# A change to a kernel

A Trainium2 kernel in Tile for eight cores. Each change is traced through the code before it is run; then its result is given, and at the end why.

## The inputs

From the reference program:

~~~python
kernel_name = 'mk_macaron_d1_jaxref_r2_1cf9a4'
~~~

The reference program's inputs, by name, type and shape, before any split over the cores:

~~~text
L0_attn_x: bfloat16 [4, 2048, 512]
L0_attn_ln_w: bfloat16 [512]
L0_attn_ln_b: bfloat16 [512]
L0_attn_W_in: bfloat16 [2048, 512]
L0_attn_W_conv: bfloat16 [1024, 4]
L0_attn_b_conv: bfloat16 [1024]
L0_attn_W_xproj: bfloat16 [64, 1024]
L0_attn_W_dt: bfloat16 [1024, 32]
L0_attn_b_dt: bfloat16 [1024]
L0_attn_A_log: bfloat16 [1024, 16]
L0_attn_D_skip: bfloat16 [1024]
L0_attn_W_out: bfloat16 [512, 1024]
L0_ffn_W_r: bfloat16 [512, 512]
L0_ffn_W_k: bfloat16 [512, 512]
L0_ffn_W_v: bfloat16 [512, 512]
L0_ffn_mu_r: bfloat16 [512]
L0_ffn_mu_k: bfloat16 [512]
~~~

## The kernel

This version passes the check below.

~~~python
import numpy as np
import concourse.bass as bass
from concourse import mybir
from concourse.libnrt import (
    PhysicalAddress,
    get_dma_mask_from_physical,
    logical_to_physical_core_id,
)
BF = mybir.dt.bfloat16
F32 = mybir.dt.float32
ALU = mybir.AluOpType
ACT = mybir.ActivationFunctionType
POOL = mybir.EngineType.Pool
SP = mybir.EngineType.SP
P = 128
L = 2048
D = 512
TS = [256, 512, 512, 512, 256]
NCH = len(TS)
OFF = [sum(TS[:c]) for c in range(NCH)]
TM = max(TS)
HM = TM // 2
N = 16
EPS = 1e-5
GRP = 4
NG = N // GRP
def input_shard_spec():
    b = ("core_a", "core_b")
    return {
        "L0_attn_x": (b, None, None),
        "L0_attn_W_conv": ("hbm", None),
        "L0_attn_b_conv": ("hbm",),
        "L0_attn_W_xproj": (None, "hbm"),
        "L0_attn_W_dt": ("hbm", None),
        "L0_attn_b_dt": ("hbm",),
        "L0_attn_A_log": ("hbm", None),
        "L0_attn_D_skip": ("hbm",),
    }
def _narrow(mask, n):
    out = 0
    for i in range(16):
        if mask >> i & 1 and n:
            out |= 1 << i
            n -= 1
    return out
def _phys(logical):
    return logical_to_physical_core_id(logical)
class Arm:
    def __init__(self, arm):
        self.arm = arm
        self.rank = arm.logical % 8
        self.base = arm.logical - self.rank
        self.h = self.rank % 2
        self.b = self.rank // 2
    def phys(self, rank):
        return PhysicalAddress.from_phys(_phys(self.base + rank), node_id=self.arm.node_id_4)
    def mask(self, src, dst, n):
        s, d = _phys(self.base + src), _phys(self.base + dst)
        if s == d:
            return _narrow(0xFFFF, n)
        return _narrow(get_dma_mask_from_physical(s, d), n)
    def dst(self, rank, n):
        pa = self.phys(rank)
        return dict(pid=pa.pnc, routing_id=pa.rid, dma_engine_mask=self.mask(self.rank, rank, n))
def kernel(tc, ins, outs):
    nc = tc.nc
    from contextlib import ExitStack
    with ExitStack() as st:
        K(tc, nc, ins, outs, st).run()
DG = (P + 1) * GRP
NE = 8
AHEAD_A = 5
AHEAD_X = 3
LAG = 5
class K:
    def __init__(self, tc, nc, ins, outs, st):
        self.tc, self.nc, self.ins, self.out, self.st = tc, nc, ins, outs[0], st
        self.x1r, self.fr, self.xts = {}, {}, {}
    def run(self):
        tc, nc, st = self.tc, self.nc, self.st
        self.W = st.enter_context(tc.tile_pool(name="w", bufs=1))
        self.S = st.enter_context(tc.tile_pool(name="s", bufs=2))
        self.PS = st.enter_context(tc.tile_pool(name="ps", bufs=2, space=bass.MemoryType.PSUM))
        self.DR = st.enter_context(tc.tile_pool(name="dr", bufs=2, space=bass.MemoryType.DRAM))
        W = self.W
        self.xn_all = [W.tile([P, 2, 4 * HM], BF, name=f"xn_all{c}") for c in range(2)]
        self.dbl_in = [W.tile([P, TM // P, 64], F32, name=f"dbl_in{c}") for c in range(3)]
        self.y_all = [W.tile([P, 2, 4 * HM], BF, name=f"y_all{c}") for c in range(2)]
        self.halo_in = [W.tile([P, 4], BF, name=f"halo_in{c}") for c in range(NCH + 1)]
        self.obuf = self.DR.tile([8, NCH, P, HM // P, D], BF, name="obuf", bufs=1)
        nc.gpsimd.memset(self.halo_in[0][:], 0.0)
        shared = [t[:] for t in self.xn_all + self.dbl_in + self.y_all + self.halo_in]
        shared.append(self.obuf[:])
        with tc.collective(replica_groups=[list(range(8))], shared_outs=shared, sems=5 * NCH) as cc:
            self.cc = cc
            with tc.manual_schedule():
                self.body()
    def sem(self, kind, c):
        return self.cc.sems["xdyho".index(kind) * NCH + c]
    def wk(self, shape, dtype, name="wk"):
        return self.PS.tile(shape, dtype, name=name, tag="wk", bufs=3)
    def setup(self):
        nc, W, S, ins = self.nc, self.W, self.S, self.ins
        pid = nc.sync.partition_id()
        h = pid % 2
        self.h = h
        self.load_x(0)
        hx = S.tile([P, D], BF, name="hx", tag="xb_b", bufs=2)
        x = ins["L0_attn_x"]
        nc.sync.dma_start(out=hx[0:1, :], in_=x[0][TS[0] // 2 - 1:TS[0] // 2, :])
        def nat(src, shape, eng):
            t = S.tile(shape, BF, name="nat", tag="hh", bufs=4)
            eng.dma_start(out=t[:], in_=src)
            return t
        def sq(key):
            return ins[key][:].rearrange("(j p) c -> p j c", p=P)
        def raw(name, key, n, eng):
            t = W.tile([P, n], BF, name=name + "_b")
            eng.dma_start(out=t[:], in_=ins[key][:].rearrange("(k p) -> p k", p=P))
            return t
        muk_b = raw("muk", "L0_ffn_mu_k", 4, nc.scalar)
        natk = nat(sq("L0_ffn_W_k"), [P, 4, D], nc.scalar)
        mur_b = raw("mur", "L0_ffn_mu_r", 4, nc.scalar)
        natr = nat(sq("L0_ffn_W_r"), [P, 4, D], nc.sync)
        tab = np.zeros((8, P, 1), np.float32)
        for r in range(8):
            tab[r, :, 0] = r % 2
        tab = nc.inline_tensor(tab, name="half_masks")
        hm = W.tile([P, 1], F32, name="hm")
        nc.sync.dma_start(out=hm[:], in_=tab[bass.ds(pid, 1)].squeeze(0))
        for c in range(1, NCH):
            nc.sync.dma_start(out=hx[c:c + 1, :], in_=x[0][bass.ds(h * (TS[c] // 2) + OFF[c] - 1, 1), :])
        lnw_b = raw("lnw", "L0_attn_ln_w", 4, nc.scalar)
        lnb_b = raw("lnb", "L0_attn_ln_b", 4, nc.scalar)
        wcb = W.tile([P, 4, 4], BF, name="wcb")
        nc.scalar.dma_start(out=wcb[:], in_=ins["L0_attn_W_conv"][:].rearrange("(k p) j -> p k j", p=P))
        bconv_b = raw("bconv", "L0_attn_b_conv", 4, nc.scalar)
        natx = S.tile([P, D], BF, name="natx", tag="u", bufs=2)
        wx = ins["L0_attn_W_xproj"]
        nc.sync.dma_start(out=natx[0:32, :], in_=wx[0:32, :])
        nc.sync.dma_start(out=natx[32:48, :], in_=wx[48:64, :])
        nc.sync.dma_start(out=natx[48:64, :], in_=wx[32:48, :])
        natd = W.tile([P, 4, 32], BF, name="natd")
        nc.scalar.dma_start(out=natd[:], in_=ins["L0_attn_W_dt"][:].rearrange("(k p) r -> p k r", p=P))
        alb = W.tile([P, 4, N], BF, name="alb")
        nc.sync.dma_start(out=alb[:], in_=ins["L0_attn_A_log"][:].rearrange("(k p) n -> p k n", p=P))
        bdt_b = raw("bdt", "L0_attn_b_dt", 4, nc.scalar)
        dsk_b = raw("dsk", "L0_attn_D_skip", 4, nc.scalar)
        ident32 = S.tile([P, P], F32, name="ident32", bufs=1, tag="x2")
        nc.gpsimd.memset(ident32[:], 0.0)
        nc.gpsimd.affine_select(out=ident32[:], in_=ident32[:], compare_op=ALU.not_equal, fill=1.0,
                                base=0, pattern=[[-1, P]], channel_multiplier=1)
        self.ident = W.tile([P, P], BF, name="ident")
        nc.gpsimd.tensor_copy(self.ident[:], ident32[:])
        self.state = W.tile([P, 4, N], F32, name="state")
        nc.gpsimd.memset(self.state[:], 0.0)
        self.mhalf = W.tile([P, 2], F32, name="mhalf")
        nc.gpsimd.memset(self.mhalf[:], -0.5)
        self.carry = W.tile([P, 4, 3], BF, name="carry")
        nc.gpsimd.memset(self.carry[:], 0.0)
        xt = self.xts[0]
        nb = TS[0] // 2 // P
        self.xb0 = []
        for i in range(nb):
            self.xb0.append(list(self.norm(xt[:, i, :], "_f"))[1])
        def f32(src, n, name):
            t = W.tile([P, n], F32, name=name)
            nc.vector.tensor_copy(t[:], src[:])
            return t
        def one_minus(src, name):
            t = W.tile([P, 4], F32, name=name)
            nc.vector.tensor_scalar(out=t[:], in0=src[:], scalar1=-1.0, scalar2=1.0, op0=ALU.mult, op1=ALU.add)
            return t
        muk = f32(muk_b, 4, "muk")
        muk1 = one_minus(muk, "muk1")
        mur = f32(mur_b, 4, "mur")
        mur1 = one_minus(mur, "mur1")
        self.nev = 0
        def evac(out, in_, scale=None, eng=None):
            self.nev += 1
            e = eng or ("a" if self.nev % 2 else "v")
            if e == "a":
                if scale is None:
                    nc.scalar.copy(out=out, in_=in_)
                else:
                    nc.scalar.activation(out, in_, ACT.Identity, scale=scale)
            else:
                if scale is None:
                    nc.vector.tensor_copy(out, in_)
                else:
                    nc.vector.tensor_scalar(out=out, in0=in_, scalar1=scale, scalar2=None, op0=ALU.mult)
        def transpose_in(natt, emit):
            for k in range(4):
                ps = self.wk([P, 4 * P], BF)
                for j in range(4):
                    nc.tensor.transpose(out=ps[:, j * P:(j + 1) * P], in_=natt[:, j, k * P:(k + 1) * P],
                                        identity=self.ident[:])
                emit(k, ps)
        self.wrm, self.wrp, self.wkm, self.wkp, self.wv = (
            W.tile([P, 4, D], BF, name=n) for n in ("wrm", "wrp", "wkm", "wkp", "wv"))
        def two(dm, dp, m, m1):
            def emit(k, ps):
                evac(dm[:, k, :], ps[:], m[:, k:k + 1], "a")
                evac(dp[:, k, :], ps[:], m1[:, k:k + 1], "v")
            return emit
        transpose_in(natk, two(self.wkm, self.wkp, muk, muk1))
        natv = nat(sq("L0_ffn_W_v"), [P, 4, D], nc.sync)
        self.halo = W.tile([P, 4, NCH], BF, name="halo")
        xb8 = list(self.norm(hx[0:NCH, :], "_b", NCH))[1]
        ps = self.wk([P, 4, 8], BF)
        for k in range(4):
            nc.tensor.transpose(out=ps[:, k, 0:NCH], in_=xb8[:, k * P:(k + 1) * P], identity=self.ident[:NCH, :NCH])
        nc.vector.tensor_copy(self.halo[:], ps[:, :, 0:NCH])
        nc.vector.tensor_scalar(out=self.halo[:, :, 0], in0=self.halo[:, :, 0], scalar1=hm[:, 0:1], scalar2=None,
                                op0=ALU.mult)
        transpose_in(natr, two(self.wrm, self.wrp, mur, mur1))
        def src_in(z):
            return ins["L0_attn_W_in"][bass.ds(h * D + z * 2 * D, D), :].rearrange("(j p) c -> p j c", p=P)
        nat0 = nat(src_in(0), [P, 4, D], nc.sync)
        transpose_in(natv, lambda k, ps: evac(self.wv[:, k, :], ps[:], 0.25))
        nat1 = nat(src_in(1), [P, 4, D], nc.sync)
        lnw = f32(lnw_b, 4, "lnw")
        self.win = W.tile([P, 4, 2, D], BF, name="win")
        self.bin = W.tile([P, 2, 4], F32, name="bin")
        def rest():
            for z, natt in enumerate((nat0, nat1)):
                bps = self.PS.tile([P, 4], F32, name="bps", tag="yp", bufs=1)
                for k in range(4):
                    ps = self.wk([P, 4 * P], BF)
                    for j in range(4):
                        nc.tensor.transpose(out=ps[:, j * P:(j + 1) * P], in_=natt[:, j, k * P:(k + 1) * P],
                                            identity=self.ident[:])
                    raw_t = S.tile([P, D], BF, name="raww", tag="th_b", bufs=2)
                    nc.scalar.copy(out=raw_t[:], in_=ps[:])
                    nc.gpsimd.tensor_scalar(out=self.win[:, k, z, :], in0=raw_t[:], scalar1=lnw[:, k:k + 1],
                                            scalar2=1.0, op0=ALU.mult, op1=ALU.mult)
                    for j in range(4):
                        nc.tensor.matmul(bps[:, j:j + 1], raw_t[:, j * P:(j + 1) * P], lnb_b[:, k:k + 1],
                                         start=(k == 0 and j == 0), stop=(k == 3), skip_group_check=True)
                    yield
                nc.vector.tensor_copy(self.bin[:, z, :], bps[:])
            wc = f32(wcb[:].rearrange("p k j -> p (k j)"), 16, "wc")
            self.bconv = f32(bconv_b, 4, "bconv")
            self.convd = W.tile([P, 4, 4, P], BF, name="convd")
            for k in range(4):
                for j in range(4):
                    nc.gpsimd.tensor_scalar(out=self.convd[:, k, j, :], in0=self.ident[:],
                                            scalar1=wc[:, 4 * k + j:4 * k + j + 1],
                                            scalar2=1.0, op0=ALU.mult, op1=ALU.mult)
            yield
            self.wx = W.tile([P, 4, 64], BF, name="wx")
            ps = self.wk([P, 4, 64], BF)
            for k in range(4):
                nc.tensor.transpose(out=ps[:, k, :], in_=natx[0:64, k * P:(k + 1) * P], identity=self.ident[:64, :64])
            nc.vector.tensor_copy(self.wx[:], ps[:])
            self.wdt = W.tile([32, 4, P], BF, name="wdt")
            ps = self.wk([32, 4, P], BF)
            for k in range(4):
                nc.tensor.transpose(out=ps[:, k, :], in_=natd[:, k, :], identity=self.ident[:])
            nc.vector.tensor_copy(self.wdt[:], ps[:])
            yield
            self.A = W.tile([P, 4, N], F32, name="A")
            nc.scalar.activation(self.A[:], alb[:], ACT.Exp)
            nc.vector.tensor_scalar(out=self.A[:], in0=self.A[:], scalar1=-1.0, scalar2=None, op0=ALU.mult)
            self.bdt = f32(bdt_b, 4, "bdt")
            dsk = f32(dsk_b, 4, "dsk")
            self.dskd = W.tile([P, 4, P], BF, name="dskd")
            for k in range(4):
                nc.gpsimd.tensor_scalar(out=self.dskd[:, k, :], in0=self.ident[:], scalar1=dsk[:, k:k + 1],
                                        scalar2=1.0, op0=ALU.mult, op1=ALU.mult)
            yield
        return rest()
    def late(self):
        nc, W, S = self.nc, self.W, self.S
        self.wout = W.tile([P, 2, 4, D], BF, name="wout")
        ts = []
        for o in range(2):
            off = self.h * D if o == 0 else (1 - self.h) * D
            t = S.tile([P, 4, D], BF, name="nat", tag=("y", "x2")[o], bufs=1)
            nc.sync.dma_start(out=t[:], in_=self.ins["L0_attn_W_out"][:, bass.ds(off, D)].rearrange(
                "(j p) c -> p j c", p=P))
            ts.append(t)
        zero = S.tile([P, DG], BF, name="zero", tag="th_b", bufs=2)
        nc.gpsimd.memset(zero[:], 0.0)
        self.dz = [self.DR.tile([NG * TM // P, P * DG], BF, name=f"dz{i}", bufs=1) for i in range(2)]
        for i in (1, 0):
            nc.sync.dma_start(out=self.dz[i][:].rearrange("r (t s) -> t r s", s=DG),
                              in_=zero[:].unsqueeze(1).to_broadcast([P, NG * TM // P, DG]))
        for _ in range(4):
            yield
        for o in range(2):
            for k in range(4):
                ps = self.wk([P, D], BF)
                for j in range(4):
                    nc.tensor.transpose(out=ps[:, j * P:(j + 1) * P], in_=ts[o][:, j, k * P:(k + 1) * P],
                                        identity=self.ident[:])
                nc.scalar.copy(out=self.wout[:, o, k, :], in_=ps[:])
                yield
    def load_x(self, c):
        nc, H = self.nc, TS[c] // 2
        xt = self.S.tile([P, HM // P, D], BF, name="xt", tag="xt", bufs=1)
        src = self.ins["L0_attn_x"][0][bass.ds(self.h * H + OFF[c], H), :].rearrange("(i p) d -> p i d", p=P)
        nc.sync.dma_start(out=xt[:, 0:H // P, :], in_=src)
        self.xts[c] = xt
    def stats(self, a, who, p=P):
        nc = self.nc
        bs = self.S.tile([P, 6], F32, name="bs", tag="bs" + who, bufs=2)
        mv = self.S.tile([P, 2], F32, name="mv", tag="mv" + who, bufs=3)
        nc.vector.bn_stats(out=bs[:p, :], in_=a)
        nc.vector.bn_aggr(out=mv[:p, :], in_=bs[:p, :])
        return mv
    def norm(self, a, who, p=P):
        mv = self.stats(a, who, p)
        r = self.S.tile([P, 2], F32, name="rr", tag="rr" + who, bufs=2)
        self.nc.vector.tensor_scalar(out=r[:p, 1:2], in0=mv[:p, 1:2], scalar1=EPS, scalar2=None, op0=ALU.add)
        self.nc.gpsimd.tensor_tensor(out=r[:p, 0:1], in0=r[:p, 1:2], in1=self.mhalf[:p, 0:1], op=ALU.pow)
        yield
        xb = self.S.tile([P, D], BF, name="xb", tag="xb" + who, bufs=2)
        self.nc.vector.tensor_scalar(out=xb[:p, :], in0=a, scalar1=mv[:p, 0:1], scalar2=r[:p, 0:1],
                                     op0=ALU.subtract, op1=ALU.mult)
        yield xb[:p, :]
    def to_channels(self, src, i, dst):
        nc = self.nc
        ps = self.wk([P, 4, P], BF)
        for k in range(4):
            nc.tensor.transpose(out=ps[:, k, :], in_=src[:, k * P:(k + 1) * P], identity=self.ident[:])
        nc.scalar.copy(out=dst[:, :, i * P:(i + 1) * P], in_=ps[:])
    def ffn(self, xnT, H, fast, emit, who):
        nc, S = self.nc, self.S
        nb, mg = H // P, 512 // H
        ka = S.tile([P, 4, HM], BF, name="ka", tag="ka" + who, bufs=1)
        krs = []
        def square(m, kr):
            eng = nc.vector if fast else nc.gpsimd
            eng.tensor_tensor(out=ka[:, m:m + mg, :H], in0=kr, in1=kr, op=ALU.mult)
        for m2 in range(0, 4, mg):
            ps = self.wk([P, mg, H], F32)
            for mi in range(mg):
                m = m2 + mi
                for k in range(4):
                    nc.tensor.matmul(ps[:, mi, :], self.wkm[:, k, m * P:(m + 1) * P], xnT[:, k, 1:H + 1],
                                     start=(k == 0), stop=False)
                for k in range(4):
                    nc.tensor.matmul(ps[:, mi, :], self.wkp[:, k, m * P:(m + 1) * P], xnT[:, k, 0:H],
                                     start=False, stop=(k == 3))
                if mi % (mg // 2) == mg // 2 - 1 and mi < mg - 1:
                    yield "hold"
            kr = S.tile([P, mg * H], BF, name="kr", tag="kr" + who, bufs=1)
            kr = kr[:].rearrange("p (m t) -> p m t", m=mg)
            nc.scalar.activation(kr, ps[:], ACT.Relu)
            yield
            square(m2, kr)
        ths = []
        for i in range(nb):
            ps = self.wk([P, D], F32)
            for k in range(4):
                nc.tensor.matmul(ps[:], xnT[:, k, 1 + i * P:1 + (i + 1) * P], self.wrm[:, k, :],
                                 start=(k == 0), stop=False)
            yield "hold"
            for k in range(4):
                nc.tensor.matmul(ps[:], xnT[:, k, i * P:(i + 1) * P], self.wrp[:, k, :], start=False, stop=(k == 3))
            th = S.tile([P, D], BF, name="th", tag="th" + who, bufs=2)
            nc.scalar.activation(th[:], ps[:], ACT.Tanh, scale=0.5)
            ths.append(th)
            yield
        def block(i):
            ps = self.wk([P, D], F32)
            for k in range(4):
                nc.tensor.matmul(ps[:], ka[:, k, i * P:(i + 1) * P], self.wv[:, k, :], start=(k == 0), stop=(k == 3))
            yield "hold"
            yield "hold"
            g = S.tile([P, D], F32, name="g", tag="g" + who, bufs=2 if who == "_f" else 1)
            nc.vector.scalar_tensor_tensor(out=g[:], in0=ths[i][:], scalar=1.0, in1=ps[:], op0=ALU.add, op1=ALU.mult)
            if not fast:
                yield
            yield from emit(i, g)
        yield from self.stagger([block(i) for i in range(nb)], 2)
    def stagger(self, gens, gap):
        live, step = [], 0
        while gens or live:
            if gens and step % gap == 0:
                live.append(gens.pop(0))
            said = []
            for g in list(live):
                w = next(g, "end")
                if w == "end":
                    live.remove(g)
                else:
                    said.append(w)
            if said or gens:
                yield "hold" if "hold" in said else None
            step += 1
    def front(self, c, rest=None):
        nc, S, tc, cc = self.nc, self.S, self.tc, self.cc
        T = TS[c]
        H, nb, nt = T // 2, T // 2 // P, T // P
        fast = rest is not None
        eng = nc.vector if fast else nc.gpsimd
        xt = self.xts[c]
        xnT = S.tile([P, 4, HM + 1], BF, name="xnT", tag="xnT_f", bufs=1)
        nc.scalar.copy(out=xnT[:, :, 0:1], in_=self.halo[:, :, c:c + 1])
        def start(i):
            if c == 0:
                xb = self.xb0[i]
            else:
                norm = self.norm(xt[:, i, :], "_f")
                next(norm)
                yield
                yield
                yield
                xb = next(norm)
                yield
            self.to_channels(xb, i, xnT[:, :, 1:])
            yield
        yield from self.stagger([start(i) for i in range(nb)], 1)
        x1r = S.tile([P, HM // P, D], BF, name="x1r", tag="x1r", bufs=3)
        self.x1r[c] = x1r
        xs_flat = S.tile([P, 4 * HM], BF, name="xs_own", tag="xs_own", bufs=1)[:, :4 * H]
        xs_own = xs_flat.rearrange("p (k t) -> p k t", k=4)
        def emit(i, g):
            eng.tensor_tensor(out=g[:], in0=g[:], in1=xt[:, i, :], op=ALU.add)
            if not fast:
                yield
                yield
            mv = self.stats(g[:], "_f")
            tq = S.tile([P, 3], F32, name="tq", tag="tq", bufs=2)
            sc = S.tile([P, 6], F32, name="sc", tag="sc", bufs=2)
            nc.vector.tensor_scalar(out=tq[:, 0:1], in0=mv[:, 1:2], scalar1=EPS, scalar2=None, op0=ALU.add)
            nc.vector.reciprocal(out=tq[:, 2:3], in_=tq[:, 0:1])
            nc.vector.tensor_scalar(out=tq[:, 1:2], in0=mv[:, 1:2], scalar1=tq[:, 2:3], scalar2=EPS,
                                    op0=ALU.mult, op1=ALU.add)
            nc.gpsimd.tensor_tensor(out=sc[:, 0:2], in0=tq[:, 0:2], in1=self.mhalf[:, 0:2], op=ALU.pow)
            eng.tensor_tensor(out=sc[:, 3:4], in0=sc[:, 0:1], in1=sc[:, 1:2], op=ALU.mult)
            xb = S.tile([P, D], BF, name="xb", tag="xb_f", bufs=2)
            if fast:
                nc.vector.tensor_scalar(out=xb[:], in0=g[:], scalar1=mv[:, 0:1], scalar2=sc[:, 3:4],
                                        op0=ALU.subtract, op1=ALU.mult)
            nc.gpsimd.tensor_scalar(out=sc[:, 4:5], in0=sc[:, 0:1], scalar1=1.0, scalar2=1.0, op0=ALU.add, op1=ALU.mult)
            nc.gpsimd.tensor_scalar(out=sc[:, 5:6], in0=sc[:, 0:1], scalar1=mv[:, 0:1], scalar2=-1.0,
                                    op0=ALU.mult, op1=ALU.mult)
            if not fast:
                yield
                yield
                yield
                nc.vector.tensor_scalar(out=xb[:], in0=g[:], scalar1=mv[:, 0:1], scalar2=sc[:, 3:4],
                                        op0=ALU.subtract, op1=ALU.mult)
                yield
            self.to_channels(xb, i, xs_own)
            nc.scalar.activation(x1r[:, i, :], g[:], ACT.Identity, scale=sc[:, 4:5], bias=sc[:, 5:6])
            yield
        yield from self.ffn(xnT, H, fast, emit, "_f")
        if c + 1 < NCH:
            self.load_x(c + 1)
        yield
        xf = self.xn_all[c % 2][:, :, :4 * H]
        xa = xf.rearrange("p f (k t) -> p f k t", k=4)
        for arm in tc.SwitchCoreId([POOL], n=128):
            a = Arm(arm)
            for r in (a.rank ^ 1, a.rank):
                cc.remote_dma(xf[:, a.h], xs_flat, remote_sem=self.sem("x", c), **a.dst(r, NE))
        cc.wait_inc(self.sem("x", c), 2 * NE, acquire=[xf])
        if rest is not None:
            for _ in rest:
                pass
        for _ in range(5):
            yield
        xs = S.tile([P, 4, TM + 3], BF, name="xs", tag="xs", bufs=1)
        xc, zs, de, uT = [], [], [], []
        nc.scalar.copy(out=xs[:, :, 0:3], in_=self.carry[:])
        for m in range(4):
            ps = self.wk([P, 2, H], F32)
            for k in range(4):
                nc.tensor.matmul(ps[:], self.win[:, k, 0, m * P:(m + 1) * P], xa[:, :, k, :],
                                 start=(k == 0), stop=(k == 3))
            nc.scalar.activation(xs[:, m, 3:3 + T].rearrange("p (f t) -> p f t", f=2), ps[:], ACT.Identity,
                                 bias=self.bin[:, 0, m:m + 1])
            yield
        nc.scalar.copy(out=self.carry[:], in_=xs[:, :, T:T + 3])
        def batch(mm, act):
            pss = []
            yield "want"
            for m in range(4):
                if m == 3:
                    yield "lock"
                    act(0, pss[0])
                ps = self.wk([P, T], F32)
                mm(m, ps)
                pss.append(ps)
                if m < 2:
                    yield "lock"
            for m in range(1, 4):
                act(m, pss[m])
            yield
        def conv(m, ps):
            for j in range(4):
                nc.tensor.matmul(ps[:], self.convd[:, m, j, :], xs[:, m, j:j + T], start=(j == 0), stop=(j == 3))
        def silu_x(m, ps):
            t = S.tile([P, TM], BF, name="xc", tag="xc", bufs=6)
            nc.scalar.activation(t[:, :T], ps[:], ACT.Silu, bias=self.bconv[:, m:m + 1])
            xc.append(t[:, :T])
        yield from batch(conv, silu_x)
        ps = self.wk([P, nt, 64], F32)
        for tb in range(nt):
            for k in range(4):
                nc.tensor.matmul(ps[:, tb, :], xc[k][:, tb * P:(tb + 1) * P], self.wx[:, k, :],
                                 start=(k == 0), stop=(k == 3))
        mine = S.tile([P, TM // P, 64], F32, name="mine", tag="u", bufs=2)[:, :nt]
        nc.scalar.copy(out=mine, in_=ps[:])
        yield
        yield
        di = self.dbl_in[c % 3][:, :nt]
        for arm in tc.SwitchCoreId([POOL], n=128):
            a = Arm(arm)
            cc.remote_dma(di, mine, remote_sem=self.sem("d", c), **a.dst(a.rank ^ 1, NE))
        cc.wait_inc(self.sem("d", c), NE, acquire=[di])
        def zin(m, ps):
            for k in range(4):
                nc.tensor.matmul(ps[:].rearrange("p (f t) -> p f t", f=2), self.win[:, k, 1, m * P:(m + 1) * P],
                                 xa[:, :, k, :], start=(k == 0), stop=(k == 3))
        def silu_z(m, ps):
            t = S.tile([P, TM], BF, name="zs", tag="zs", bufs=6)
            nc.scalar.activation(t[:, :T], ps[:], ACT.Silu, bias=self.bin[:, 1, m:m + 1])
            zs.append(t[:, :T])
        yield from batch(zin, silu_z)
        yield
        dbl = S.tile([P, TM // P, 64], BF, name="dbl", tag="dbl", bufs=2)
        nc.vector.tensor_tensor(out=dbl[:, :nt], in0=mine, in1=di, op=ALU.add)
        yield
        ps = self.wk([64, nt, P], BF)
        for tb in range(nt):
            nc.tensor.transpose(out=ps[:, tb, :], in_=dbl[:, tb, :], identity=self.ident[:])
        dT = S.tile([P, TM], BF, name="dT", tag="kr_f", bufs=1)[0:48]
        nc.scalar.copy(out=dT[:, :T], in_=ps[0:48].rearrange("r b t -> r (b t)"))
        cd = self.DR.tile([N, TM], BF, name="cd", bufs=2)
        nc.sync.dma_start(out=cd[:, :T], in_=dT[32:48, :T])
        bd, cr = [], []
        if c > 0:
            dz = self.dz[c % 2]
            for tb in range(nt):
                nc.sync.dma_start(out=dz[:].rearrange("(g b) (t s) -> t b g s", g=NG, s=DG)[:, tb, :, 0:GRP],
                                  in_=dbl[:, tb, 48:64].rearrange("p (g n) -> p g n", n=GRP))
        def bc(g):
            t = S.tile([P, TM // P, P, GRP], BF, name="bd", tag="bd", bufs=5)
            if c == 0:
                for tb in range(nt):
                    nc.gpsimd.affine_select(
                        out=t[:, tb],
                        in_=dbl[:, tb, 48 + g * GRP:48 + (g + 1) * GRP].unsqueeze(1).to_broadcast([P, P, GRP]),
                        pattern=[[-1, P], [0, GRP]], compare_op=ALU.is_equal, fill=0.0, base=0, channel_multiplier=1)
            else:
                nb4 = TM // P
                nc.sync.dma_start(out=t[:, :nt].rearrange("p b t n -> p b (t n)"),
                                  in_=dz[g * nb4:g * nb4 + nt, 0:P * P * GRP].rearrange("b (t f) -> t b f", t=P))
            bd.append(t)
            t = S.tile([P, GRP, TM], BF, name="cr", tag="cr", bufs=5)
            nc.sync.dma_start(out=t[:, :, :T], in_=cd[g * GRP:(g + 1) * GRP, :T].partition_broadcast(P))
            cr.append(t)
        self.fr[c] = (xc, zs, de, uT, bd, cr, bc)
        bc(0)
        yield
        def dtp(m, ps):
            nc.tensor.matmul(ps[:], self.wdt[:, m, :], dT[0:32, :T], start=True, stop=True)
        def softplus(m, ps):
            t = S.tile([P, TM], BF, name="de", tag="de", bufs=6)
            nc.scalar.activation(t[:, :T], ps[:], ACT.Softplus, bias=self.bdt[:, m:m + 1])
            de.append(t[:, :T])
        yield from batch(dtp, softplus)
        def turn(m):
            u = S.tile([P, TM], BF, name="u", tag="u", bufs=2)[:, :T]
            nc.vector.tensor_tensor(out=u, in0=de[m], in1=xc[m], op=ALU.mult)
            if m and c == 0:
                bc(m)
            yield
            if not fast:
                yield
            ps = self.wk([P, nt, P], BF)
            for tb in range(nt):
                nc.tensor.transpose(out=ps[:, tb, :], in_=u[:, tb * P:(tb + 1) * P], identity=self.ident[:])
            t = S.tile([P, TM // P, P], BF, name="uT", tag="uT", bufs=6)
            nc.scalar.copy(out=t[:, :nt], in_=ps[:])
            uT.append(t)
            yield
        yield from self.stagger([turn(m) for m in range(4)], 1)
    def scan(self):
        nc, S, tc, cc = self.nc, self.S, self.tc, self.cc
        its = [(c, m, n) for c in range(NCH) for m in range(4) for n in range(N)]
        dA, px, hh, accs, yps, ys = {}, {}, {}, [], {}, {}
        fronts, backs = [], [self.late()]
        def ex(g):
            c, m, n = its[g]
            t = S.tile([P, TM], F32, name="dA", tag="dA", bufs=AHEAD_A + 1)[:, :TS[c]]
            nc.scalar.activation(t, self.fr[c][2][m], ACT.Exp, scale=self.A[:, m, n:n + 1])
            dA[g] = t
        def dbx(g):
            c, m, n = its[g]
            uT, bd = self.fr[c][3:5]
            t = self.PS.tile([P, TM], F32, name="px", tag="px", bufs=4)[:, :TS[c]]
            for tb in range(TS[c] // P):
                nc.tensor.matmul(t[:, tb * P:(tb + 1) * P], uT[m][:, tb, :], bd[n // GRP][:, tb, :, n % GRP],
                                 start=True, stop=True)
            px[g] = t
        def acc(g):
            c, m, n = its[g]
            xc, zs = self.fr[c][0:2]
            if n == 0:
                yps[c, m] = self.PS.tile([P, TM], F32, name="yp", tag="yp", bufs=1)[:, :TS[c]]
                nc.tensor.matmul(yps[c, m], self.dskd[:, m, :], xc[m], start=True, stop=False)
            nc.tensor.matmul(yps[c, m], self.ident[:], hh[g][:, n % GRP, :], start=False, stop=(n == N - 1))
        def gate(c, m):
            H = TS[c] // 2
            if m == 0:
                ys[c] = S.tile([P, 2, 4 * HM], BF, name="y", tag="y", bufs=1)[:, :, :4 * H]
            nc.vector.tensor_tensor(out=ys[c][:, :, m * H:(m + 1) * H], in0=yps[c, m].rearrange("p (f t) -> p f t", f=2),
                                    in1=self.fr[c][1][m].rearrange("p (f t) -> p f t", f=2), op=ALU.mult)
        def swap(c):
            H = TS[c] // 2
            ya, y = self.y_all[c % 2][:, :, :4 * H], ys[c]
            for arm in tc.SwitchCoreId([POOL], n=128):
                a = Arm(arm)
                cc.remote_dma(ya[:, 1], y[:, 1 - a.h], remote_sem=self.sem("y", c), **a.dst(a.rank ^ 1, NE))
                cc.remote_dma(ya[:, 0], y[:, a.h], remote_sem=self.sem("y", c), **a.dst(a.rank, NE))
            cc.wait_inc(self.sem("y", c), 2 * NE, acquire=[ya])
        said = {id(fronts): None, id(backs): None}
        def run(gens):
            other = backs if gens is fronts else fronts
            if said[id(other)] == "lock":
                return False
            if said[id(gens)] == "want" and said[id(other)] == "hold":
                return False
            while gens:
                said[id(gens)] = next(gens[0], "end")
                if said[id(gens)] != "end":
                    return True
                gens.pop(0)
            said[id(gens)] = None
            return False
        def flush(gens):
            other = backs if gens is fronts else fronts
            while gens:
                if not run(gens) and gens:
                    run(other)
        tasks = []
        def due(g, f):
            tasks.append((g, f))
        def do_tasks(g):
            while True:
                ready = [t for t in tasks if t[0] <= g]
                if not ready:
                    return
                t = min(ready, key=lambda t: t[0])
                tasks.remove(t)
                t[1]()
        total = len(its)
        for g in range(AHEAD_A):
            ex(g)
        for g in range(AHEAD_X):
            dbx(g)
        for g in range(total):
            c, m, n = its[g]
            i = g % (4 * N)
            if i == 0 and c + 1 < NCH:
                fronts.append(self.front(c + 1))
            if i == 4 * N - AHEAD_A - 1:
                flush(fronts)
            if g + AHEAD_A < total:
                ex(g + AHEAD_A)
            if g + AHEAD_X < total:
                dbx(g + AHEAD_X)
            if n % GRP == 0:
                hh[g] = S.tile([P, GRP * TM], BF, name="hh", tag="hh", bufs=4)[:, :GRP * TS[c]].rearrange(
                    "p (j t) -> p j t", j=GRP)
            else:
                hh[g] = hh[g - 1]
            nc.vector.tensor_tensor_scan(out=hh[g][:, n % GRP, :], data0=dA.pop(g), data1=px.pop(g),
                                         initial=self.state[:, m, n:n + 1], op0=ALU.mult, op1=ALU.add)
            if n % GRP == GRP - 1:
                q = n // GRP
                if c + 1 < NCH:
                    nc.vector.tensor_copy(self.state[:, m, q * GRP:(q + 1) * GRP], hh[g][:, :, TS[c] - 1])
                nc.gpsimd.tensor_tensor(out=hh[g], in0=hh[g], in1=self.fr[c][5][q][:, :, :TS[c]], op=ALU.mult)
                for j in range(GRP):
                    due(g + LAG + (j if q else 3 + j // 2), lambda k=g - GRP + 1 + j: acc(k))
                if m == 3 and q and c + 1 < NCH:
                    due(max(g + 1, g - i + 4 * N - AHEAD_A), lambda c=c, q=q: self.fr[c + 1][6](q))
                if n == N - 1:
                    due(g + LAG + GRP + 1, lambda c=c, m=m: gate(c, m))
                    if m == 3:
                        def send(c=c):
                            swap(c)
                            if c + 1 < NCH:
                                backs.append(self.wait(4))
                                backs.append(self.back(c))
                        due(g + LAG + GRP + 3, send)
            do_tasks(g)
            run(fronts)
            if i % 8 == 7:
                run(fronts)
            if i % 2 == 0 or c == NCH - 1:
                run(backs)
        do_tasks(1 << 30)
        flush(backs)
        for _ in self.back(NCH - 1, True):
            pass
    def wait(self, n):
        for _ in range(n):
            yield
    def back(self, c, fast=False):
        nc, S, tc, cc = self.nc, self.S, self.tc, self.cc
        T = TS[c]
        H, nb = T // 2, T // 2 // P
        eng = nc.vector if fast else nc.gpsimd
        ya = self.y_all[c % 2][:, :, :4 * H].rearrange("p o (k t) -> p o k t", k=4)
        x1r = self.x1r.pop(c)
        xnT = S.tile([P, 4, HM + 1], BF, name="xnT", tag="xnT_b", bufs=1)
        x2 = S.tile([P, HM // P, D], F32, name="x2", tag="x2", bufs=1)
        for i in range(nb):
            ps = self.wk([P, D], F32)
            for o in range(2):
                for k in range(4):
                    nc.tensor.matmul(ps[:], ya[:, o, k, i * P:(i + 1) * P], self.wout[:, o, k, :],
                                     start=(o + k == 0), stop=(o + k == 4))
                if o == 0:
                    yield "hold"
            yield "hold"
            nc.vector.tensor_tensor(out=x2[:, i, :], in0=ps[:], in1=x1r[:, i, :], op=ALU.add)
        def start(i):
            norm = self.norm(x2[:, i, :], "_b")
            next(norm)
            if not fast:
                yield
                yield
            xb = next(norm)
            if not fast:
                yield
            self.to_channels(xb, i, xnT[:, :, 1:])
            yield
        yield from self.stagger([start(i) for i in range(nb)], 1)
        last = S.tile([P, 4], BF, name="last", tag="last", bufs=2)
        nc.scalar.copy(out=last[:], in_=xnT[:, :, H])
        yield
        hi = self.halo_in[c]
        for arm in tc.SwitchCoreId([POOL], n=128):
            a = Arm(arm)
            to = c if a.h == 0 else c + 1
            if to < NCH:
                cc.remote_dma(self.halo_in[to][:], last[:], remote_sem=self.sem("h", to), **a.dst(a.rank ^ 1, 4))
            if a.h == 1 or c > 0:
                cc.wait_inc(self.sem("h", c), 4, acquire=[hi[:]])
        for _ in range(4):
            yield
        nc.scalar.copy(out=xnT[:, :, 0], in_=hi[:])
        ot = S.tile([P, HM // P, D], BF, name="ot", tag="ot", bufs=1)
        def emit(i, g):
            eng.tensor_tensor(out=ot[:, i, :], in0=g[:], in1=x2[:, i, :], op=ALU.add)
            yield
        yield from self.ffn(xnT, H, fast, emit, "_b")
        yield
        ob = self.obuf
        for arm in tc.SwitchCoreId([POOL], n=128):
            a = Arm(arm)
            cc.remote_dma(ob[a.rank, c][:, :nb], ot[:, :nb], remote_sem=self.sem("o", c), **a.dst(0, NE))
        if not fast:
            for _ in range(6):
                yield
        for arm in tc.SwitchCoreId([POOL, SP], n=128):
            a = Arm(arm)
            if a.rank == 0:
                cc.wait_inc(self.sem("o", c), 8 * NE, acquire=[ob[:, c]])
                for r in range(8):
                    t0 = OFF[c] + (r % 2) * H
                    dst = self.out[r // 2, t0:t0 + H, :]
                    nc.sync.dma_start(out=dst.rearrange("(i p) d -> p i d", p=P), in_=ob[r, c][:, :nb])
        yield
    def body(self):
        rest = self.setup()
        for _ in self.front(0, rest):
            pass
        self.scan()
~~~

## The check

Each version is built for the chip and then run in the instruction-level simulator with its race detector on. The run must end, and the outputs must be finite and agree with the reference within bounds. A version can fail by a data race, a semaphore race, a deadlock, NaN or inf, wrong values, a read of memory that it has not written, or a refusal by the build. The simulator fills memory that was never written with NaN and refuses most reads of bytes that still belong to an earlier tile. Tile gives a tile its slot at its first write; tiles of one tag take their slots in the order in which the code first writes them, while other ready work may be reordered; a deadlock over slots is found when the kernel is built.

## Change 1, to the kernel above

~~~diff
--- before.py
+++ after.py
@@ -71,7 +71,7 @@
 NE = 8
 AHEAD_A = 5
 AHEAD_X = 3
-LAG = 5
+LAG = 6
 class K:
     def __init__(self, tc, nc, ins, outs, st):
         self.tc, self.nc, self.ins, self.out, self.st = tc, nc, ins, outs[0], st
@@ -162,7 +162,7 @@
         nb = TS[0] // 2 // P
         self.xb0 = []
         for i in range(nb):
-            self.xb0.append(list(self.norm(xt[:, i, :], "_f"))[1])
+            self.xb0.append(list(self.norm(xt[:, i, :], "_f", fast=True))[2])
         def f32(src, n, name):
             t = W.tile([P, n], F32, name=name)
             nc.vector.tensor_copy(t[:], src[:])
@@ -206,7 +206,7 @@
         transpose_in(natk, two(self.wkm, self.wkp, muk, muk1))
         natv = nat(sq("L0_ffn_W_v"), [P, 4, D], nc.sync)
         self.halo = W.tile([P, 4, NCH], BF, name="halo")
-        xb8 = list(self.norm(hx[0:NCH, :], "_b", NCH))[1]
+        xb8 = list(self.norm(hx[0:NCH, :], "_b", NCH, True))[2]
         ps = self.wk([P, 4, 8], BF)
         for k in range(4):
             nc.tensor.transpose(out=ps[:, k, 0:NCH], in_=xb8[:, k * P:(k + 1) * P], identity=self.ident[:NCH, :NCH])
@@ -309,15 +309,24 @@
         nc.vector.bn_stats(out=bs[:p, :], in_=a)
         nc.vector.bn_aggr(out=mv[:p, :], in_=bs[:p, :])
         return mv
-    def norm(self, a, who, p=P):
+    def norm(self, a, who, p=P, fast=False):
+        nc = self.nc
         mv = self.stats(a, who, p)
-        r = self.S.tile([P, 2], F32, name="rr", tag="rr" + who, bufs=2)
-        self.nc.vector.tensor_scalar(out=r[:p, 1:2], in0=mv[:p, 1:2], scalar1=EPS, scalar2=None, op0=ALU.add)
-        self.nc.gpsimd.tensor_tensor(out=r[:p, 0:1], in0=r[:p, 1:2], in1=self.mhalf[:p, 0:1], op=ALU.pow)
-        yield
+        r = self.S.tile([P, 3], F32, name="rr", tag="rr" + who, bufs=2)
+        eng = nc.vector if fast else nc.gpsimd
+        yield
+        eng.tensor_scalar(out=r[:p, 1:2], in0=mv[:p, 1:2], scalar1=EPS, scalar2=1.0, op0=ALU.add, op1=ALU.mult)
+        nc.gpsimd.tensor_tensor(out=r[:p, 0:1], in0=r[:p, 1:2], in1=self.mhalf[:p, 0:1], op=ALU.pow)
         xb = self.S.tile([P, D], BF, name="xb", tag="xb" + who, bufs=2)
-        self.nc.vector.tensor_scalar(out=xb[:p, :], in0=a, scalar1=mv[:p, 0:1], scalar2=r[:p, 0:1],
-                                     op0=ALU.subtract, op1=ALU.mult)
+        if not fast:
+            eng.tensor_scalar(out=r[:p, 2:3], in0=r[:p, 0:1], scalar1=mv[:p, 0:1], scalar2=-1.0,
+                              op0=ALU.mult, op1=ALU.mult)
+        yield
+        if fast:
+            nc.vector.tensor_scalar(out=xb[:p, :], in0=a, scalar1=mv[:p, 0:1], scalar2=r[:p, 0:1],
+                                    op0=ALU.subtract, op1=ALU.mult)
+        else:
+            nc.scalar.activation(xb[:p, :], a, ACT.Identity, scale=r[:p, 0:1], bias=r[:p, 2:3])
         yield xb[:p, :]
     def to_channels(self, src, i, dst):
         nc = self.nc
@@ -369,12 +378,14 @@
                 nc.tensor.matmul(ps[:], ka[:, k, i * P:(i + 1) * P], self.wv[:, k, :], start=(k == 0), stop=(k == 3))
             yield "hold"
             yield "hold"
+            if not fast:
+                yield "hold"
             g = S.tile([P, D], F32, name="g", tag="g" + who, bufs=2 if who == "_f" else 1)
             nc.vector.scalar_tensor_tensor(out=g[:], in0=ths[i][:], scalar=1.0, in1=ps[:], op0=ALU.add, op1=ALU.mult)
             if not fast:
                 yield
             yield from emit(i, g)
-        yield from self.stagger([block(i) for i in range(nb)], 2)
+        yield from self.stagger([block(i) for i in range(nb)], 3)
     def stagger(self, gens, gap):
         live, step = [], 0
         while gens or live:
@@ -406,8 +417,9 @@
                 norm = self.norm(xt[:, i, :], "_f")
                 next(norm)
                 yield
-                yield
-                yield
+                next(norm)
+                for _ in range(5):
+                    yield
                 xb = next(norm)
                 yield
             self.to_channels(xb, i, xnT[:, :, 1:])
@@ -420,30 +432,34 @@
         def emit(i, g):
             eng.tensor_tensor(out=g[:], in0=g[:], in1=xt[:, i, :], op=ALU.add)
             if not fast:
-                yield
-                yield
+                for _ in range(4):
+                    yield
             mv = self.stats(g[:], "_f")
-            tq = S.tile([P, 3], F32, name="tq", tag="tq", bufs=2)
-            sc = S.tile([P, 6], F32, name="sc", tag="sc", bufs=2)
-            nc.vector.tensor_scalar(out=tq[:, 0:1], in0=mv[:, 1:2], scalar1=EPS, scalar2=None, op0=ALU.add)
-            nc.vector.reciprocal(out=tq[:, 2:3], in_=tq[:, 0:1])
-            nc.vector.tensor_scalar(out=tq[:, 1:2], in0=mv[:, 1:2], scalar1=tq[:, 2:3], scalar2=EPS,
-                                    op0=ALU.mult, op1=ALU.add)
-            nc.gpsimd.tensor_tensor(out=sc[:, 0:2], in0=tq[:, 0:2], in1=self.mhalf[:, 0:2], op=ALU.pow)
-            eng.tensor_tensor(out=sc[:, 3:4], in0=sc[:, 0:1], in1=sc[:, 1:2], op=ALU.mult)
+            if not fast:
+                yield
+            sc = S.tile([P, 8], F32, name="sc", tag="sc", bufs=2)
             xb = S.tile([P, D], BF, name="xb", tag="xb_f", bufs=2)
+            ts, pool = eng.tensor_scalar, nc.gpsimd
+            def power(o, i_):
+                pool.tensor_tensor(out=sc[:, o:o + 1], in0=sc[:, i_:i_ + 1], in1=self.mhalf[:, 0:1], op=ALU.pow)
+            ts(out=sc[:, 6:7], in0=mv[:, 1:2], scalar1=EPS, scalar2=1.0, op0=ALU.add, op1=ALU.mult)
+            power(0, 6)
+            ts(out=sc[:, 1:2], in0=mv[:, 1:2], scalar1=sc[:, 0:1], scalar2=sc[:, 0:1], op0=ALU.mult, op1=ALU.mult)
+            ts(out=sc[:, 7:8], in0=sc[:, 1:2], scalar1=EPS, scalar2=1.0, op0=ALU.add, op1=ALU.mult)
+            power(2, 7)
+            eng.tensor_tensor(out=sc[:, 3:4], in0=sc[:, 0:1], in1=sc[:, 2:3], op=ALU.mult)
             if fast:
                 nc.vector.tensor_scalar(out=xb[:], in0=g[:], scalar1=mv[:, 0:1], scalar2=sc[:, 3:4],
                                         op0=ALU.subtract, op1=ALU.mult)
-            nc.gpsimd.tensor_scalar(out=sc[:, 4:5], in0=sc[:, 0:1], scalar1=1.0, scalar2=1.0, op0=ALU.add, op1=ALU.mult)
-            nc.gpsimd.tensor_scalar(out=sc[:, 5:6], in0=sc[:, 0:1], scalar1=mv[:, 0:1], scalar2=-1.0,
-                                    op0=ALU.mult, op1=ALU.mult)
+            else:
+                ts(out=sc[:, 6:7], in0=sc[:, 3:4], scalar1=mv[:, 0:1], scalar2=-1.0, op0=ALU.mult, op1=ALU.mult)
+            pool.tensor_scalar(out=sc[:, 4:5], in0=sc[:, 0:1], scalar1=1.0, scalar2=1.0, op0=ALU.add, op1=ALU.mult)
+            pool.tensor_scalar(out=sc[:, 5:6], in0=sc[:, 0:1], scalar1=mv[:, 0:1], scalar2=-1.0,
+                               op0=ALU.mult, op1=ALU.mult)
             if not fast:
-                yield
-                yield
-                yield
-                nc.vector.tensor_scalar(out=xb[:], in0=g[:], scalar1=mv[:, 0:1], scalar2=sc[:, 3:4],
-                                        op0=ALU.subtract, op1=ALU.mult)
+                for _ in range(5):
+                    yield
+                nc.scalar.activation(xb[:], g[:], ACT.Identity, scale=sc[:, 3:4], bias=sc[:, 6:7])
                 yield
             self.to_channels(xb, i, xs_own)
             nc.scalar.activation(x1r[:, i, :], g[:], ACT.Identity, scale=sc[:, 4:5], bias=sc[:, 5:6])
@@ -566,6 +582,8 @@
             de.append(t[:, :T])
         yield from batch(dtp, softplus)
         def turn(m):
+            if not fast and m == 0:
+                yield
             u = S.tile([P, TM], BF, name="u", tag="u", bufs=2)[:, :T]
             nc.vector.tensor_tensor(out=u, in0=de[m], in1=xc[m], op=ALU.mult)
             if m and c == 0:
@@ -661,6 +679,7 @@
             if i == 0 and c + 1 < NCH:
                 fronts.append(self.front(c + 1))
             if i == 4 * N - AHEAD_A - 1:
+                print('STEP', c, self.fi, len(fronts))
                 flush(fronts)
             if g + AHEAD_A < total:
                 ex(g + AHEAD_A)
@@ -672,11 +691,11 @@
             else:
                 hh[g] = hh[g - 1]
             nc.vector.tensor_tensor_scan(out=hh[g][:, n % GRP, :], data0=dA.pop(g), data1=px.pop(g),
-                                         initial=self.state[:, m, n:n + 1], op0=ALU.mult, op1=ALU.add)
+                                         initial=self.state[:, m, n:n + 1] if c else 0.0, op0=ALU.mult, op1=ALU.add)
             if n % GRP == GRP - 1:
                 q = n // GRP
                 if c + 1 < NCH:
-                    nc.vector.tensor_copy(self.state[:, m, q * GRP:(q + 1) * GRP], hh[g][:, :, TS[c] - 1])
+                    nc.gpsimd.tensor_copy(self.state[:, m, q * GRP:(q + 1) * GRP], hh[g][:, :, TS[c] - 1])
                 nc.gpsimd.tensor_tensor(out=hh[g], in0=hh[g], in1=self.fr[c][5][q][:, :, :TS[c]], op=ALU.mult)
                 for j in range(GRP):
                     due(g + LAG + (j if q else 3 + j // 2), lambda k=g - GRP + 1 + j: acc(k))
@@ -692,8 +711,8 @@
                                 backs.append(self.back(c))
                         due(g + LAG + GRP + 3, send)
             do_tasks(g)
-            run(fronts)
-            if i % 8 == 7:
+            if fronts: self.fi = i
+            if i >= 6:
                 run(fronts)
             if i % 2 == 0 or c == NCH - 1:
                 run(backs)
@@ -724,11 +743,14 @@
             yield "hold"
             nc.vector.tensor_tensor(out=x2[:, i, :], in0=ps[:], in1=x1r[:, i, :], op=ALU.add)
         def start(i):
-            norm = self.norm(x2[:, i, :], "_b")
+            norm = self.norm(x2[:, i, :], "_b", fast=fast)
             next(norm)
             if not fast:
                 yield
-                yield
+            next(norm)
+            if not fast:
+                for _ in range(3):
+                    yield
             xb = next(norm)
             if not fast:
                 yield
~~~

### Trace

1. Hunks, in order.
 - `LAG` 5→6: timing of `acc`, `gate`, `send`; tags `hh`, `yp`, `y`.
 - Setup: `norm(..., fast=True)`, result index 2.
 - `norm`: three yields; `rr` is [P,3]; the non-fast arithmetic moves to Pool and ScalarE.
 - `ffn`: a third "hold" when not fast; stagger gap 2→3.
 - `start` in `front`: more yields.
 - `emit` in `front`: `tq` dropped, `sc` is [P,8], new order of arithmetic.
 - `turn`: an extra yield for m = 0 when not fast; tag `u`.
 - `scan`: a print, `self.fi`, `initial` 0.0 for c = 0, state copy on Pool, one front run per i from i = 6.
 - `start` in `back`: three `next(norm)` calls.

2. `norm` yields. First: after `stats`. Second: after the small arithmetic. Third: `xb`. Setup takes `[2]`, which is `xb`. In `front`, `next`, `next`, then `xb = next(norm)`; `back` does the same, fast included. Every consumer gets the third value.

3. `norm` operands. Non-fast: Pool writes r1 = var+eps, r0 = r1^-0.5, r2 = r0·mean·(-1); ScalarE computes r0·a + r2, which is (a-mean)·r0. All operands are SBUF and scale and bias are [P,1] columns, a form the page on ScalarE allows. Column 2 is read only when not fast, and that branch writes it first.

4. `emit` values. sc6 = var+eps, sc0 = sc6^-0.5, sc1 = var·sc0², sc7 = sc1+eps, sc2 = sc7^-0.5, sc3 = sc0·sc2. The old tq1 was var/(var+eps)+eps, the same quantity. sc6 is then rewritten as -mean·sc3 after `power(0, 6)` read it, and Tile tracks that. The fast branch does not read the new sc6. Values agree.

5. `self.fi`: is it set before the print? The print is at i = 58. At c = 0, i = 0 a front is appended and `if fronts: self.fi = i` runs in that iteration. It is set.

6. `LAG` against `hh` (4 slots). A group starting at g0 has its last `acc` at g0+3+6+3 = g0+12 for q > 0, and g0+3+6+4 = g0+13 for q = 0. The slot is written again at g0+16. For `yp` (1 slot): last `acc` at last+9, `gate` at last+11, next `acc` with n = 0 at last+4+6+3 = last+13. For `y`: `send` at i = 12 of the next chunk, next `gate(·,0)` at 15+11 = 26. In `late`, `ts[0]` in tag `y` is transposed by i = 14. All precede reuse.

7. State. Pool copies `hh[g][:, :, TS[c]-1]` before its own in-place multiply of `hh[g]`. The next reads are by the scans of the next chunk, 61 to 64 steps on, under Tile's wait. At c = 0 the initial is 0.0, equal to the memset value.

8. PSUM tag `wk`, 3 slots. `block(0)` holds ps on steps 0 to 2, consumes it on step 3, and `block(1)` is appended at step 3 but runs after `block(0)` in `live`. `g_b` (1 slot): block 0 writes at step 3 and is read at step 4; block 1 writes at step 6. The "hold" still reaches `run`, since `stagger` returns it if any member says it.

9. Front schedule for c+1 = 4 (H = 128, nb = 1, mg = 4): start 8, square 2, ths 2, block 16, load 1, five, loop 4: 38 yields. Conv ends at 43, z at 50, hence i = 55 at the earliest. `zs` has 6 slots, so `zs[3]` needs `gate(c,1)`, at 16+15+11 = 42. It is past. The nb = 2 fronts are longer (46 before conv) and finish in `flush` at i = 58, before `ex` first needs the new `de` at i = 59.

10. `u` has 2 slots; does the new yield break it? Stagger gap 1. Step 0: turn 0 only yields. Step 1: u0 and u1 written. Step 2: turns 0 and 1 yield and turn 2 writes u2. Step 3: u0 and u1 are transposed. So u2's first write is issued before u0's last reader; earlier, turn 0 transposed in step 2 ahead of turn 2's write.

11. Is that a cycle? VectorE waits at u2 for the release of u0, that is for TensorE's transposes of u0. Those need u0 (written earlier), `ident` and a `wk` slot (the dtp readers are on ScalarE, issued earlier). A cycle needs a TensorE instruction between u2 and those transposes that depends on later VectorE work. By step 9 the turns run inside `flush`, where `run(fronts)` succeeds each time and no back or scan step comes between. VectorE stalls, TensorE proceeds, u0 is freed. u3 is written at step 3 after u1's transposes. How `manual_schedule` treats this is not shown; the stated slot rule lets the ready transposes go on.

12. Backs grow: is `y_all` still ordered? Back(0) takes about 34 runs including the wait, from c = 1, i = 12; back(1) 44, from about c = 2, i = 18 to c = 3, i = 42; back(2) starts about c = 3, i = 44. It reads `ya` on its runs 5 to 9 and has Pool norm arithmetic by about run 10, near c = 4, i = 3, allowing three runs lost to "lock". `swap(3)` goes out at c = 4, i = 12. Pool's norm depends through x2 on the `ya` matmuls, so the peer's later y message follows its reads, and `swap(4)` follows the wait on that message. About eight iterations remain.

13. `x1r` (3 slots): chunk 4 writes near c = 3, i = 33; back(1) read chunk 1's by about c = 2, i = 36. Free in time. The new `last` and `halo_in` timing keeps send before wait on both halves.

14. Weighing. Arithmetic and yield counts match; the slots and remote buffers keep their order. The riskiest new access is the write of u2 in `turn`, closed by the transposes `in_=u[:, tb * P:(tb + 1) * P]`, which wait on nothing VectorE issues later. If the builder takes slots strictly in program order, a deadlock would be the failure. The forecast is a pass.

Verdict before the run: it passes the check (chance of passing: 71 in 100).

### Result

The version passed the check.

## Why change 1 passed

A near version deadlocked:

~~~text
concourse.bass_interp.DeadlockException: Deadlock detected!
Tile xc_1844 (needed by I-1845, InstActivation from kernel.py::515) is waiting for a slot of tag 'xc' (without tag= or offset=, a tile's tag is its name) of pool 's' (bufs=6); all of that tag's slots are held by xc_1833, xc_1840, xc_1842, xc_851, xc_853, xc_855.
If the tiles on a line above must be live at the same time, raise bufs= for their tag or give some of them another tag.
Core 0, ins I-1850, InstMatmult from kernel.py::521 deadlocked waiting for instruction I-1845, InstActivation from kernel.py::515 to complete in instruction I-1850
[cut]
~~~

From that version to this one:

~~~diff
--- before.py
+++ after.py
@@ -713,8 +713,6 @@
             do_tasks(g)
             if fronts: self.fi = i
-            run(fronts)
-            if i % 4 == 3:
-                if fronts: self.fi = i
-            run(fronts)
+            if i >= 6:
+                run(fronts)
             if i % 2 == 0 or c == NCH - 1:
                 run(backs)
~~~

The place that failed is tag `xc`: six slots, four tiles a chunk. A new chunk's `xc[2]` needs the old `xc[0]` freed and its `xc[3]` needs the old `xc[1]`. The last reader of old `xc[1]` is the `self.dskd` matmul in `acc`, queued by `due(g + LAG + (j if q else 3 + j // 2), ...)` at i = 16+3+6+3 = 28. A front for H = 256 yields 46 times before conv, and all four of its `silu_x` calls fall on run 51.

The near version called `run(fronts)` twice every step, so with no run lost, run 51 fell at i = 25. There ScalarE waited for a slot that only the matmul of i = 28 could free. TensorE, in order, stood at a matmul that needs that activation and was issued ahead of the one of i = 28. The message fits: `xc_1844` waits, held by three new tiles (`xc_1833`, `xc_1840`, `xc_1842`) and three old ones (`xc_851`, `xc_853`, `xc_855`). I-1850, likely the `self.wx` projection, waits on I-1845.

Here `if i >= 6:` with a single `run(fronts)` puts run 51 at i = 56 or later, and run 43 of the shorter last front at i = 48, both after 28. The rule, from the code and the message: when all of a tag's slots are held, the last reader that is to free one must not be issued, on an in-order queue, behind the next writer or work that needs it.

On a chip. No chip run of this version is shown, and a pass in the simulator leaves that open.

The trace in hindsight. Step 9 decided it by recounting when the front's stages fall against the scan. It tested `zs[3]` against i = 42 but never `xc[3]` against i = 28, where the near version failed, so the reasons close it only in part. In this version `zs` has the smaller margin in the last front: 58 against 42, where `xc` has 48 against 28.

Step 12 is false twice. "reads `ya` on its runs 5 to 9": the matmuls fall on runs 5 to 8, and run 9 adds `x2`. "`swap(4)` follows the wait on that message": `cc.wait_inc` executes nothing and holds no engine, so the order rests on data-dependent Pool work, likely the norm arithmetic of `back(3)`.

Step 11 leaned on slot behaviour under `manual_schedule`. The pass settles, for the simulator, that the `u` order of step 10 does not deadlock.

To carry over. When a change alters how often an interleaved generator is advanced, count the run on which it writes each slot-limited tile, and check that the old tile's last reader is not issued, on an in-order queue, behind that write or work that needs it.
